# A change to a kernel

A Trainium2 kernel in Tile for eight cores. Each change is traced through the code before it is run; then its result is given, and at the end why.

## The inputs

From the reference program:

~~~python
kernel_name = 'mk_adj_preln_d2_adj_256_422be1'
~~~

The reference program's inputs, by name, type and shape, before any split over the cores:

~~~text
x: bfloat16 [64, 256, 256]
adj: bfloat16 [64, 256, 256]
L0_gnn_W: bfloat16 [256, 256]
L0_gnn_b: bfloat16 [256]
L1_gnn_w_se: bfloat16 [3, 256]
L1_gnn_b_se: bfloat16 [3]
L1_gnn_conv1_w: bfloat16 [256, 256, 1]
L1_gnn_bn1_g: bfloat16 [256]
L1_gnn_bn1_b: bfloat16 [256]
L1_gnn_bn1_m: bfloat16 [256]
L1_gnn_bn1_v: bfloat16 [256]
L1_gnn_conv2_w: bfloat16 [256, 256, 17]
L1_gnn_bn2_g: bfloat16 [256]
L1_gnn_bn2_b: bfloat16 [256]
L1_gnn_bn2_m: bfloat16 [256]
L1_gnn_bn2_v: bfloat16 [256]
L1_gnn_w_msg: bfloat16 [256, 256]
L1_gnn_b_msg: bfloat16 [256]
L1_gnn_w_ih: bfloat16 [768, 512]
L1_gnn_b_ih: bfloat16 [768]
L1_gnn_w_hh: bfloat16 [768, 256]
L1_gnn_b_hh: bfloat16 [768]
~~~

## The kernel

This version passes the check below. Lines that stand in the diff are not repeated here, as marked.

~~~python
from contextlib import ExitStack
import concourse.bass as bass
import concourse.tile as tile
from concourse import mybir
BF = mybir.dt.bfloat16
F32 = mybir.dt.float32
ACTF = mybir.ActivationFunctionType
ALU = mybir.AluOpType
AX = mybir.AxisListType
EPS = 1e-5
C8 = ("core_a", "core_b", "hbm")
NB = 8
def input_shard_spec():
    return {
        "x": (C8, None, None),
        "adj": (C8, None, None),
        "L1_gnn_conv2_w": ("core_a", "core_b", None),
        "L1_gnn_w_ih": ("hbm", ("core_a", "core_b")),
    }
def kernel(tc, ins, outs):
    nc = tc.nc
    out = outs[0]
# ... lines 23 to 30 stand in the diff
        ps = ctx.enter_context(tc.tile_pool(name="ps", bufs=8, space=bass.MemoryType.PSUM))
        def bank(dt=F32):
# ... lines 33 to 69 stand in the diff
        voff = {}
        r = 0
        for n in vec_names:
            a = ins[n]
            k = 1
            for s in a.shape:
# ... lines 76 to 118 stand in the diff
        hhT = cst.tile([128, 2, 6, 128], BF, name="hhT")
        def prep_small(w):
            bk = bank(BF)
            for ic in range(2):
                for oc in range(2):
                    nc.tensor.transpose(bk[:, ic * 256 + oc * 128: ic * 256 + oc * 128 + 128],
                                        wnat[:, w, oc, ic * 128:ic * 128 + 128], ident[:])
            nc.scalar.copy(wT[:, w].rearrange("p a b -> p (a b)"), bk[:, 0:512])
        def prep_gru():
            bk = bank(BF)
            for j in range(3):
                nc.tensor.transpose(bk[:, j * 128:j * 128 + 128], ihnat[:, j], ident[:])
            nc.scalar.copy(gmine[:].rearrange("p k o -> p (k o)"), bk[:, 0:384])
        def prep_hh():
            for c in range(2):
                bk = bank(BF)
# ... lines 135 to 151 stand in the diff
        def gw(k, gi, oc):
            j = gi * 2 + oc
            if k >= 4:
                return hhT[:, k - 4, j]
            return gall[:, 2 * k + j // 3, (j % 3) * 128:(j % 3) * 128 + 128]
        vc = cst.tile([128, 64], F32, name="vc")
        vd = cst.tile([128, 32], F32, name="vd")
        wse = cst.tile([128, 2, 3], BF, name="wse")
        BN1S, BN1B, BN2B, BR, BZ, BNI, BNH = 0, 2, 6, 8, 10, 12, 14
        def prep_vec():
            def V(n, i=0, k=2):
                o = voff["L1_gnn_" + n] + i
                return vc[:, o:o + k]
            bk = bank(BF)
            nc.tensor.transpose(bk[:, 0:64], vrow[:], ident[0:64, 0:64])
            nc.vector.tensor_copy(vc[:], bk[:, 0:64])
            nc.vector.tensor_copy(wse[:].rearrange("p c s -> p s c"), V("w_se", 0, 6).rearrange("p (s c) -> p s c", c=2))
# ... lines 169 to 196 stand in the diff
                    for t in range(2):
# ... lines 198 to 223 stand in the diff
                    og = pg[:, fc * 256:fc * 256 + 256]
                    lw = [u[:, 2 * i + mc, fc * 128:fc * 128 + 128] for mc in range(2)]
                    nc.tensor.matmul(og, lw[0], ats[p][:, i, 0], start=True, stop=False)
                    nc.tensor.matmul(og[:, 0:128], lw[0], ident[:], start=False, stop=False)
# ... lines 228 to 262 stand in the diff
        HW = 274
        hps = [cst.tile([128, 2, 2, HW], BF, name=f"hp{i}") for i in range(2)]
        Fs = [cst.tile([128, 4, 128], BF, name=f"F{i}") for i in range(2)]
        TAs = [cst.tile([128, 512], BF, name=f"TA{i}") for i in range(2)]
# ... lines 267 to 273 stand in the diff
                gp.memset(TAs[i][:], 0.0)
                gp.memset(TBs[i][:], 0.0)
        st4 = {}
        def conv1(p):
            hT, hp = hTs[p], hps[p % 2]
            for oc in range(2):
                b1 = bank()
                for ic in range(2):
                    nc.tensor.matmul(b1[:], wT[:, 1, ic, oc * 128:oc * 128 + 128], hT[:, ic].rearrange("p b t n -> p (b t n)"),
                                     start=(ic == 0), stop=(ic == 1))
                for b in range(2):
# ... lines 285 to 290 stand in the diff
            nc.vector.tensor_sub(Tv[0], hpv[:, :, 0:272], hpv[:, :, 2:274])
# ... lines 292 to 317 stand in the diff
            sq = wk.tile([128, 4, 1], F32, name="sq")
            nc.vector.tensor_copy(s[:], pss[:, 0:12].rearrange("p (j k) -> p j k", k=3))
            g = gp
            g.tensor_copy(Fp[:, :, 0:3], s[:])
            g.tensor_copy(Fp[:, :, 3:6], s[:])
            g.tensor_tensor(Fp[:, :, 6:9], s[:], Fp[:, :, 0:3], op=ALU.subtract)
            g.tensor_tensor(sq3[:], s[:], s[:], op=ALU.mult)
            g.tensor_tensor(sq[:], sq3[:, :, 0:1], sq3[:, :, 1:2], op=ALU.add)
            g.tensor_tensor(sq[:], sq[:], sq3[:, :, 2:3], op=ALU.add)
            g.tensor_copy(Fp[:, :, 9:10], sq[:])
            g.tensor_tensor(Fp[:, :, 10:11], sq[:], Fp[:, :, 9:10], op=ALU.subtract)
            g.tensor_tensor(Fp[:, :, 64:67], Fp[:, :, 0:3], Fp[:, :, 0:3], op=ALU.add)
# ... lines 330 to 345 stand in the diff
                    nc.tensor.matmul(pd[:, mt * 256:mt * 256 + 256], TA[:, i * 256 + mt * 128:i * 256 + mt * 128 + 128],
                                     TB[:, i * 256:i * 256 + 256], start=True, stop=True)
                A = wk.tile([128, 2, 256], BF, name="A")
                nc.scalar.activation(A[:].rearrange("p a b -> p (a b)"), pd[:], ACTF.Exp)
# ... lines 350 to 355 stand in the diff
                    for mt in range(2):
                        nc.tensor.matmul(pn[:, i * 256:i * 256 + 256], msg[:, 2 * i + mt, dc * 128:dc * 128 + 128], As[i][:, mt],
                                         start=(mt == 0), stop=(mt == 1))
                nc.scalar.copy(xn[:, dc], pn[:])
        def conv2(p):
            hT, T = hTs[p], st4[p, "T"]
            src = [(T[0], 0), (T[1], 0), (T[2], 0), (T[0], 1)]
# ... lines 363 to 372 stand in the diff
                            tt, off = src[k]
                            o0 = 3 * g + off
                            rhs = tt[:, ic, :, o0:o0 + 255:2]
                            nc.tensor.matmul(dst[k], c2w(g, k, ic, oc), rhs, start=first, stop=(k in (1, 2) and g == 5 and ic == 1))
# ... lines 377 to 461 stand in the diff
~~~

## The check

Each version is built for the chip and then run in the instruction-level simulator with its race detector on. The run must end, and the outputs must be finite and agree with the reference within bounds. A version can fail by a data race, a semaphore race, a deadlock, NaN or inf, wrong values, a read of memory that it has not written, or a refusal by the build. The simulator fills memory that was never written with NaN and refuses most reads of bytes that still belong to an earlier tile. Tile gives a tile its slot at its first write; tiles of one tag take their slots in the order in which the code first writes them, while other ready work may be reordered; a deadlock over slots is found when the kernel is built.

## Change 1, to the kernel above

~~~diff
--- before.py
+++ after.py
@@ -23,8 +23,10 @@
     x_d, adj_d = ins["x"], ins["adj"]
     groups = [list(range(8))]
     gp = nc.gpsimd
-    quad = gp.partition_id() // 4
-    half = nc.vector.partition_id() % 2
+    half = nc.scalar.partition_id() % 2
+    vq = nc.vector.partition_id()
+    vhalf = vq % 2
+    vquad = vq // 4
     with ExitStack() as ctx:
         cst = ctx.enter_context(tc.tile_pool(name="cst", bufs=1))
         wk = ctx.enter_context(tc.tile_pool(name="wk", bufs=2))
@@ -33,37 +35,47 @@
             n = 512 if dt == F32 else 1024
             return ps.tile([128, n], dt, name="bk", tag="bk")
         CW = 128 * 17
-        c2nat = cst.tile([128, 2 * CW], BF, name="c2nat")
-        nc.sync.dma_start(out=c2nat[:, 0:CW], in_=ins["L1_gnn_conv2_w"].rearrange("o i k -> o (i k)"))
+        c2nat = cst.tile([128, CW], BF, name="c2nat")
         x = cst.tile([128, NB, 2, 256], BF, name="x")
         adj = cst.tile([128, NB, 2, 256], BF, name="adj")
         wnat = cst.tile([128, 3, 2, 256], BF, name="wnat")
-        def load_pair(p):
-            sl = slice(2 * p, 2 * p + 2)
-            nc.scalar.dma_start(out=adj[:, sl].rearrange("p b t m -> p b (t m)"), in_=adj_d[sl].rearrange("b (p t) m -> p b (t m)", p=128))
-            nc.sync.dma_start(out=x[:, sl].rearrange("p b t m -> p b (t m)"), in_=x_d[sl].rearrange("b (p t) m -> p b (t m)", p=128))
-        load_pair(0)
-        bnown = cst.tile([128, 2], BF, name="bnown")
-        gp.dma_start(out=bnown[:, 0:1], in_=ins["L1_gnn_bn2_g"][bass.ds(quad * 128, 128)].unsqueeze(1))
-        gp.dma_start(out=bnown[:, 1:2], in_=ins["L1_gnn_bn2_v"][bass.ds(quad * 128, 128)].unsqueeze(1))
-        nc.scalar.dma_start(out=wnat[:, 0], in_=ins["L0_gnn_W"].rearrange("(t p) f -> p t f", p=128))
-        brow = cst.tile([1, 515], BF, name="brow")
-        nc.sync.dma_start(out=brow[:, 0:256], in_=ins["L0_gnn_b"][:].unsqueeze(0))
-        load_pair(1)
+        bnall = cst.tile([128, 2, 2], BF, name="bnall")
+        brow = cst.tile([128, 515], BF, name="brow")
         ihnat = cst.tile([128, 3, 128], BF, name="ihnat")
         hhnat = cst.tile([128, 6, 256], BF, name="hhnat")
-        nc.sync.dma_start(out=ihnat[:], in_=ins["L1_gnn_w_ih"].rearrange("(j p) i -> p j i", p=128))
+        vrow = cst.tile([64, 128], BF, name="vrow")
+        def load_adj(eng, p):
+            sl = slice(2 * p, 2 * p + 2)
+            eng.dma_start(out=adj[:, sl].rearrange("p b t m -> p b (t m)"), in_=adj_d[sl].rearrange("b (p t) m -> p b (t m)", p=128))
+        def load_x(eng, p):
+            sl = slice(2 * p, 2 * p + 2)
+            eng.dma_start(out=x[:, sl].rearrange("p b t m -> p b (t m)"), in_=x_d[sl].rearrange("b (p t) m -> p b (t m)", p=128))
+        nc.vector.memset(vrow[:], 0.0)
+        nc.vector.memset(brow[:], 0.0)
+        mhalf = cst.tile([128, 8], F32, name="mhalf")
+        nc.vector.memset(mhalf[:], -0.5)
+        sel = cst.tile([128, 2], F32, name="sel")
+        nc.vector.memset(sel[:, 0:1], 1.0)
+        nc.vector.memset(sel[:, 1:2], 0.0)
+        ones = cst.tile([128, 128], BF, name="ones")
+        nc.vector.memset(ones[:], 0.0)
+        nc.vector.memset(ones[0:1, :], 1.0)
         ident = cst.tile([128, 128], BF, name="ident")
         gp.memset(ident[:], 1.0)
         gp.affine_select(out=ident[:], in_=ident[:], compare_op=ALU.is_equal, fill=0.0,
                          base=0, pattern=[[-1, 128]], channel_multiplier=1)
-        ones = cst.tile([1, 128], BF, name="ones")
-        nc.vector.memset(ones[:], 1.0)
-        mhalf = cst.tile([128, 8], F32, name="mhalf")
-        nc.vector.memset(mhalf[:], -0.5)
-        nc.vector.memset(c2nat[:, CW:], 0.0)
-        vrow = cst.tile([64, 128], BF, name="vrow")
-        nc.vector.memset(vrow[:], 0.0)
+        load_adj(nc.scalar, 0)
+        load_x(nc.sync, 0)
+        nc.scalar.dma_start(out=c2nat[:], in_=ins["L1_gnn_conv2_w"].rearrange("o i k -> o (i k)"))
+        nc.sync.dma_start(out=bnall[:, 0], in_=ins["L1_gnn_bn2_g"].rearrange("(c p) -> p c", p=128))
+        nc.sync.dma_start(out=bnall[:, 1], in_=ins["L1_gnn_bn2_v"].rearrange("(c p) -> p c", p=128))
+        nc.sync.dma_start(out=wnat[:, 0], in_=ins["L0_gnn_W"].rearrange("(t p) f -> p t f", p=128))
+        load_adj(nc.scalar, 1)
+        load_x(nc.sync, 1)
+        nc.sync.dma_start(out=ihnat[:], in_=ins["L1_gnn_w_ih"].rearrange("(j p) i -> p j i", p=128))
+        nc.sync.dma_start(out=brow[0:1, 0:256], in_=ins["L0_gnn_b"][:].unsqueeze(0))
+        nc.sync.dma_start(out=wnat[:, 1], in_=ins["L1_gnn_conv1_w"].rearrange("(t p) f o -> p t (f o)", p=128))
+        nc.sync.dma_start(out=wnat[:, 2], in_=ins["L1_gnn_w_msg"].rearrange("(t p) f -> p t f", p=128))
         vec_names = ["L1_gnn_bn1_g", "L1_gnn_bn1_b", "L1_gnn_bn1_m", "L1_gnn_bn1_v",
                      "L1_gnn_bn2_g", "L1_gnn_bn2_b", "L1_gnn_bn2_m", "L1_gnn_bn2_v",
                      "L1_gnn_b_ih", "L1_gnn_b_hh", "L1_gnn_w_se"]
@@ -76,43 +88,47 @@
                 k *= s
             k //= 128
             v = a[:] if len(a.shape) == 1 else a[:, :].flatten()
-            gp.dma_start(out=vrow[r:r + k, :], in_=v.rearrange("(k p) -> k p", p=128))
+            nc.sync.dma_start(out=vrow[r:r + k, :], in_=v.rearrange("(k p) -> k p", p=128))
             voff[n] = r
             r += k
-        gp.dma_start(out=brow[:, 256:512], in_=ins["L1_gnn_b_msg"][:].unsqueeze(0))
-        gp.dma_start(out=brow[:, 512:515], in_=ins["L1_gnn_b_se"][:].unsqueeze(0))
-        nc.sync.dma_start(out=wnat[:, 1], in_=ins["L1_gnn_conv1_w"].rearrange("(t p) f o -> p t (f o)", p=128))
-        nc.sync.dma_start(out=wnat[:, 2], in_=ins["L1_gnn_w_msg"].rearrange("(t p) f -> p t f", p=128))
+        nc.sync.dma_start(out=brow[0:1, 256:512], in_=ins["L1_gnn_b_msg"][:].unsqueeze(0))
+        nc.sync.dma_start(out=brow[0:1, 512:515], in_=ins["L1_gnn_b_se"][:].unsqueeze(0))
         nc.sync.dma_start(out=hhnat[:], in_=ins["L1_gnn_w_hh"].rearrange("(j p) i -> p j i", p=128))
-        load_pair(2)
-        load_pair(3)
+        for p in (2, 3):
+            load_adj(nc.sync, p)
+            load_x(nc.sync, p)
         c2c = cst.tile([128, 9, 128], BF, name="c2c")
         sdiag = cst.tile([128, 128], BF, name="sdiag")
-        nident = cst.tile([128, 128], BF, name="nident")
         GG = cst.tile([128, 3, 3, 128], F32, name="GG")
         e02 = cst.tile([128, 3, 128], F32, name="e02")
         c2mine = cst.tile([128, 3, 4, 128], BF, name="c2mine")
         c2all = cst.tile([128, 8, 12 * 128], BF, name="c2all")
         pw = cst.tile([128, 8], F32, name="pw")
         pwo = cst.tile([128, 8], F32, name="pwo")
-        def c2cols(off):
-            return c2nat[:, bass.ds(off, CW)].rearrange("p (i k) -> p k i", k=17)
-        nc.vector.tensor_copy(c2c[:, 0:8], c2cols(half * 9)[:, 0:8])
-        nc.vector.tensor_copy(c2c[:, 8:9], c2cols(half * (CW - 8) + 8)[:, 0:1])
-        nc.vector.tensor_scalar(pw[:, 4:5], bnown[:, 1:2], EPS, None, op0=ALU.add)
-        gp.tensor_tensor(pwo[:, 4:5], pw[:, 4:5], mhalf[:, 4:5], op=ALU.pow)
-        nc.vector.tensor_mul(pwo[:, 5:6], bnown[:, 0:1], pwo[:, 4:5])
-        nc.vector.tensor_scalar(sdiag[:], ident[:], pwo[:, 5:6], 0.5, op0=ALU.mult, op1=ALU.mult)
-        for g in range(3):
-            bk = bank()
-            for j in range(3):
-                nc.tensor.matmul(bk[:, j * 128:j * 128 + 128], c2c[:, 3 * g + j], sdiag[:], start=True, stop=True)
-            nc.scalar.copy(GG[:, g].rearrange("p k o -> p (k o)"), bk[:, 0:384])
-        nc.vector.tensor_add(e02[:], GG[:, :, 0], GG[:, :, 2])
-        nc.vector.tensor_scalar(c2mine[:, :, 0], GG[:, :, 0], 2.0, None, op0=ALU.mult)
-        nc.vector.tensor_scalar(c2mine[:, :, 3], GG[:, :, 2], -2.0, None, op0=ALU.mult)
-        nc.vector.tensor_add(c2mine[:, :, 1], e02[:], GG[:, :, 1])
-        nc.vector.tensor_sub(c2mine[:, :, 2], e02[:], GG[:, :, 1])
+        c2v = c2nat[:].rearrange("p (i k) -> p k i", k=17)
+        bnown = cst.tile([128, 2], BF, name="bnown")
+        mk = cst.tile([128, 1], F32, name="mk")
+        def prep_c2a():
+            nc.scalar.copy(c2c[:, 0:8], c2v[:, bass.ds(half * 9, 8)])
+            nc.vector.tensor_copy(mk[:], sel[:, bass.ds(vhalf, 1)])
+            nc.vector.tensor_copy(bnown[:], bnall[:, :, bass.ds(vquad, 1)].rearrange("p a b -> p (a b)"))
+            nc.vector.tensor_scalar(pw[:, 4:5], bnown[:, 1:2], EPS, None, op0=ALU.add)
+            gp.tensor_tensor(pwo[:, 4:5], pw[:, 4:5], mhalf[:, 4:5], op=ALU.pow)
+        def prep_c2b():
+            nc.vector.tensor_scalar(c2c[:, 8:9], c2v[:, 8:9], mk[:], None, op0=ALU.mult)
+            nc.vector.tensor_mul(pwo[:, 5:6], bnown[:, 0:1], pwo[:, 4:5])
+            nc.vector.tensor_scalar(sdiag[:], ident[:], pwo[:, 5:6], 0.5, op0=ALU.mult, op1=ALU.mult)
+            for g in range(3):
+                bk = bank()
+                for j in range(3):
+                    nc.tensor.matmul(bk[:, j * 128:j * 128 + 128], c2c[:, 3 * g + j], sdiag[:], start=True, stop=True)
+                nc.scalar.copy(GG[:, g].rearrange("p k o -> p (k o)"), bk[:, 0:384])
+        def prep_c2c():
+            nc.vector.tensor_add(e02[:], GG[:, :, 0], GG[:, :, 2])
+            nc.vector.tensor_scalar(c2mine[:, :, 0], GG[:, :, 0], 2.0, None, op0=ALU.mult)
+            nc.vector.tensor_scalar(c2mine[:, :, 3], GG[:, :, 2], -2.0, None, op0=ALU.mult)
+            nc.vector.tensor_add(c2mine[:, :, 1], e02[:], GG[:, :, 1])
+            nc.vector.tensor_sub(c2mine[:, :, 2], e02[:], GG[:, :, 1])
         wT = cst.tile([128, 3, 2, 256], BF, name="wT")
         gmine = cst.tile([128, 3, 128], BF, name="gmine")
         gall = cst.tile([128, 8, 3 * 128], BF, name="gall")
@@ -135,17 +151,17 @@
                 for j in range(6):
                     nc.tensor.transpose(bk[:, j * 128:j * 128 + 128], hhnat[:, j, c * 128:c * 128 + 128], ident[:])
                 nc.scalar.copy(hhT[:, c].rearrange("p k o -> p (k o)"), bk[:, 0:768])
-        prep_small(0)
-        prep_gru()
         bbc = cst.tile([128, 256], F32, name="bbc")
-        pb = bank()
-        nc.tensor.matmul(pb[:, 0:256], ones[:], brow[:, 0:256], start=True, stop=True)
-        nc.scalar.copy(bbc[:], pb[:, 0:256])
-        with tc.collective(replica_groups=groups, shared_outs=[c2all[:], gall[:]], sems=2) as cc:
-            cc.remote_dma_broadcast_einops(c2all[:], c2mine[:].rearrange("p g k o -> p (g k o)"), remote_sem=cc.sems[0], repeat="R p f -> S p R f")
-            cc.remote_dma_broadcast_einops(gall[:], gmine[:].rearrange("p k o -> p (k o)"), remote_sem=cc.sems[1], repeat="R p f -> S p R f")
-            cc.wait_inc(cc.sems[0], 16, acquire=[c2all[:]])
-            cc.wait_inc(cc.sems[1], 16, acquire=[gall[:]])
+        def prep_bbc():
+            pb = bank()
+            nc.tensor.matmul(pb[:, 0:256], ones[:], brow[:, 0:256], start=True, stop=True)
+            nc.scalar.copy(bbc[:], pb[:, 0:256])
+        def exchange():
+            with tc.collective(replica_groups=groups, shared_outs=[c2all[:], gall[:]], sems=2) as cc:
+                cc.remote_dma_broadcast_einops(c2all[:], c2mine[:].rearrange("p g k o -> p (g k o)"), remote_sem=cc.sems[0], repeat="R p f -> S p R f")
+                cc.remote_dma_broadcast_einops(gall[:], gmine[:].rearrange("p k o -> p (k o)"), remote_sem=cc.sems[1], repeat="R p f -> S p R f")
+                cc.wait_inc(cc.sems[0], 16, acquire=[c2all[:]])
+                cc.wait_inc(cc.sems[1], 16, acquire=[gall[:]])
         def c2w(g, k, ic, oc):
             j = (g % 3) * 4 + k
             return c2all[:, 4 * oc + 2 * ic + g // 3, j * 128:j * 128 + 128]
@@ -169,28 +185,25 @@
             nc.vector.tensor_scalar(pw[:, 0:2], V("bn1_v"), EPS, None, op0=ALU.add)
             nc.vector.tensor_scalar(pw[:, 2:4], V("bn2_v"), EPS, None, op0=ALU.add)
             gp.tensor_tensor(pwo[:, 0:4], pw[:, 0:4], mhalf[:, 0:4], op=ALU.pow)
+            nc.vector.tensor_add(vd[:, 8:12], V("b_ih", 0, 4), V("b_hh", 0, 4))
+            nc.vector.tensor_scalar(vd[:, 8:12], vd[:, 8:12], 0.5, None, op0=ALU.mult)
+            nc.vector.tensor_copy(vd[:, 12:14], V("b_ih", 4))
+            nc.vector.tensor_copy(vd[:, 14:16], V("b_hh", 4))
+        def prep_vec2():
+            def V(n, i=0, k=2):
+                o = voff["L1_gnn_" + n] + i
+                return vc[:, o:o + k]
             nc.vector.tensor_mul(vd[:, 0:2], V("bn1_g"), pwo[:, 0:2])
             nc.vector.tensor_mul(vd[:, 4:6], V("bn2_g"), pwo[:, 2:4])
             nc.vector.tensor_mul(vd[:, 2:4], V("bn1_m"), vd[:, 0:2])
             nc.vector.tensor_mul(vd[:, 6:8], V("bn2_m"), vd[:, 4:6])
             nc.vector.tensor_sub(vd[:, 2:4], V("bn1_b"), vd[:, 2:4])
             nc.vector.tensor_sub(vd[:, 6:8], V("bn2_b"), vd[:, 6:8])
-            nc.vector.tensor_add(vd[:, 8:12], V("b_ih", 0, 4), V("b_hh", 0, 4))
-            nc.vector.tensor_scalar(vd[:, 8:12], vd[:, 8:12], 0.5, None, op0=ALU.mult)
-            nc.vector.tensor_copy(vd[:, 12:14], V("b_ih", 4))
-            nc.vector.tensor_copy(vd[:, 14:16], V("b_hh", 4))
-            nc.vector.tensor_scalar(nident[:], ident[:], -1.0, None, op0=ALU.mult)
         hTs = [cst.tile([128, 2, 2, 2, 128], BF, name=f"hT{p}") for p in range(4)]
         ats = [cst.tile([128, 2, 2, 256], BF, name=f"at{p}") for p in range(4)]
         dscs = [cst.tile([128, 12], F32, name=f"dsc{p}") for p in range(4)]
         us = {}
-        def s0(p):
-            mv = wk.tile([128, 4, 2], F32, name="mv")
-            q = wk.tile([128, 8], F32, name="q")
-            qo = wk.tile([128, 8], F32, name="qo")
-            msk = wk.tile([128, 4], F32, name="msk")
-            dsc = dscs[p]
-            u = us[p] = wk.tile([128, 4, 256], BF, name="u")
+        def s0t(p):
             pa = bank(BF)
             for i in range(2):
                 for mc in range(2):
@@ -198,26 +211,38 @@
                         o = i * 512 + mc * 256 + t * 128
                         nc.tensor.transpose(pa[:, o:o + 128], adj[:, 2 * p + i, t].rearrange("p (m c) -> p c m", c=2)[:, mc], ident[:])
             nc.scalar.copy(ats[p][:].rearrange("p i a b -> p (i a b)"), pa[:])
+        st0 = {}
+        def s0d(p):
+            mv = wk.tile([128, 4, 2], F32, name="mv")
+            q = wk.tile([128, 8], F32, name="q")
+            qo = wk.tile([128, 8], F32, name="qo")
+            msk = wk.tile([128, 4], F32, name="msk")
+            st0[p] = mv, qo, msk
             nc.vector.tensor_reduce(msk[:], adj[:, 2 * p:2 * p + 2].rearrange("p b t m -> p (b t) m"), AX.X, ALU.add)
             nc.vector.tensor_scalar(q[:, 4:8], msk[:], 1.0, 1e-37, op0=ALU.add, op1=ALU.max)
             nc.vector.tensor_scalar(msk[:], msk[:], 1.0, 0.0, op0=ALU.add, op1=ALU.is_gt)
+            gp.tensor_tensor(qo[:, 4:8], q[:, 4:8], mhalf[:, 4:8], op=ALU.pow)
+            sts = []
             for j in range(4):
                 st = wk.tile([128, 6], F32, name="st", bufs=8)
+                sts.append(st)
                 nc.vector.bn_stats(st[:], x[:, 2 * p + j // 2, j % 2])
-                nc.vector.bn_aggr(mv[:, j], st[:])
+            for j in range(4):
+                nc.vector.bn_aggr(mv[:, j], sts[j][:])
             nc.vector.tensor_scalar(q[:, 0:4], mv[:, :, 1], EPS, None, op0=ALU.add)
-            gp.tensor_tensor(qo[:], q[:], mhalf[:], op=ALU.pow)
+            gp.tensor_tensor(qo[:, 0:4], q[:, 0:4], mhalf[:, 0:4], op=ALU.pow)
+        def s0u(p):
+            mv, qo, msk = st0[p]
+            dsc = dscs[p]
+            u = us[p] = wk.tile([128, 4, 256], BF, name="u")
             nc.vector.tensor_mul(dsc[:, 0:4], qo[:, 4:8], msk[:])
             nc.vector.tensor_mul(dsc[:, 4:8], dsc[:, 0:4], qo[:, 0:4])
             nc.vector.scalar_tensor_tensor(dsc[:, 8:12], mv[:, :, 0], -1.0, dsc[:, 4:8], op0=ALU.mult, op1=ALU.mult)
             for j in range(4):
                 nc.scalar.activation(u[:, j], x[:, 2 * p + j // 2, j % 2], ACTF.Relu, bias=dsc[:, 8 + j:9 + j], scale=dsc[:, 4 + j:5 + j])
         mv2s = {}
-        def s2(p):
-            dsc, u = dscs[p], us[p]
-            mv2 = wk.tile([128, 4, 2], F32, name="mv2")
-            mv2s[p] = mv2
-            ags, pys = [], []
+        def s2a(p):
+            u = us[p]
             for i in range(2):
                 pg = bank()
                 for fc in range(2):
@@ -228,35 +253,48 @@
                     nc.tensor.matmul(og[:, 128:256], lw[1], ident[:], start=False, stop=False)
                     nc.tensor.matmul(og, lw[1], ats[p][:, i, 1], start=False, stop=True)
                 ag = wk.tile([128, 2, 256], BF, name="ag")
+                st0[p, "ag", i] = ag
                 nc.scalar.copy(ag[:].rearrange("p a b -> p (a b)"), pg[:])
-                ags.append(ag)
+        def s2y(p):
+            dsc = dscs[p]
+            mv2 = wk.tile([128, 4, 2], F32, name="mv2")
+            mv2s[p] = mv2
+            r2 = wk.tile([128, 4], F32, name="r2")
+            st0[p, "r2"] = r2
+            q2 = wk.tile([128, 4], F32, name="q2")
             for i in range(2):
                 b = 2 * p + i
                 py = bank()
                 w = wk.tile([128, 2, 256], BF, name="w")
+                ag = st0[p, "ag", i]
                 for t in range(2):
                     o = py[:, t * 256:t * 256 + 256]
                     for fc in range(2):
-                        nc.tensor.matmul(o, ags[i][:, fc, t * 128:t * 128 + 128], wT[:, 0, fc], start=(fc == 0), stop=(fc == 1))
+                        nc.tensor.matmul(o, ag[:, fc, t * 128:t * 128 + 128], wT[:, 0, fc], start=(fc == 0), stop=(fc == 1))
                 for t in range(2):
                     o = py[:, t * 256:t * 256 + 256]
                     nc.vector.scalar_tensor_tensor(w[:, t], o, dsc[:, 2 * i + t:2 * i + t + 1], bbc[:], op0=ALU.mult, op1=ALU.add)
                 nc.vector.scalar_tensor_tensor(x[:, b].rearrange("p t d -> p (t d)"), w[:].rearrange("p t d -> p (t d)"), 0.0,
                                                x[:, b].rearrange("p t d -> p (t d)"), op0=ALU.max, op1=ALU.add)
+                sts = []
                 for t in range(2):
                     st = wk.tile([128, 6], F32, name="st", bufs=8)
+                    sts.append(st)
                     nc.vector.bn_stats(st[:], x[:, b, t])
-                    nc.vector.bn_aggr(mv2[:, 2 * i + t], st[:])
-        def s3(p):
-            mv2 = mv2s[p]
-            q2 = wk.tile([128, 4], F32, name="q2")
-            r2 = wk.tile([128, 4], F32, name="r2")
-            nc.vector.tensor_scalar(q2[:], mv2[:, :, 1], EPS, None, op0=ALU.add)
-            gp.tensor_tensor(r2[:], q2[:], mhalf[:, 0:4], op=ALU.pow)
+                for t in range(2):
+                    nc.vector.bn_aggr(mv2[:, 2 * i + t], sts[t][:])
+                nc.vector.tensor_scalar(q2[:, 2 * i:2 * i + 2], mv2[:, 2 * i:2 * i + 2, 1], EPS, None, op0=ALU.add)
+                gp.tensor_tensor(r2[:, 2 * i:2 * i + 2], q2[:, 2 * i:2 * i + 2], mhalf[:, 0:2], op=ALU.pow)
+        def s3u(p):
+            mv2, r2 = mv2s[p], st0[p, "r2"]
+            for j in range(4):
+                u2 = wk.tile([128, 256], BF, name="u2", bufs=4)
+                st0[p, "u2", j] = u2
+                nc.vector.tensor_scalar(u2[:], x[:, 2 * p + j // 2, j % 2], mv2[:, j, 0:1], r2[:, j:j + 1], op0=ALU.subtract, op1=ALU.mult)
+        def s3t(p):
             pt = bank(BF)
             for j in range(4):
-                u2 = wk.tile([128, 256], BF, name="u2", bufs=4)
-                nc.vector.tensor_scalar(u2[:], x[:, 2 * p + j // 2, j % 2], mv2[:, j, 0:1], r2[:, j:j + 1], op0=ALU.subtract, op1=ALU.mult)
+                u2 = st0[p, "u2", j]
                 for dc in range(2):
                     nc.tensor.transpose(pt[:, dc * 512 + j * 128: dc * 512 + j * 128 + 128], u2[:, dc * 128:dc * 128 + 128], ident[:])
             nc.scalar.activation(hTs[p][:].rearrange("p a b t n -> p (a b t n)"), pt[:], ACTF.Relu)
@@ -267,7 +305,8 @@
         TBs = [cst.tile([128, 512], BF, name=f"TB{i}") for i in range(2)]
         def prep_l1():
             for i in range(2):
-                gp.memset(hps[i][:], 0.0)
+                gp.memset(hps[i][:, :, :, 0:8], 0.0)
+                gp.memset(hps[i][:, :, :, 264:HW], 0.0)
                 gp.memset(Fs[i][:], 0.0)
                 gp.memset(Fs[i][:, :, 11:13], 1.0)
                 gp.memset(Fs[i][:, :, 64 + 9:64 + 11], -1.0)
@@ -285,6 +324,8 @@
                     nc.scalar.activation(hp[:, oc, b, 8:264].rearrange("p (n t) -> p t n", t=2),
                                          b1[:, b * 256:b * 256 + 256].rearrange("p (t n) -> p t n", t=2), ACTF.Relu,
                                          bias=vd[:, BN1B + oc:BN1B + oc + 1], scale=vd[:, BN1S + oc:BN1S + oc + 1])
+        def c1T(p):
+            hp = hps[p % 2]
             T = [wk.tile([128, 2, 2, 272], BF, name=f"T{k}") for k in range(3)]
             hpv = hp[:].rearrange("p c b n -> p (c b) n")
             Tv = [t[:].rearrange("p c b n -> p (c b) n") for t in T]
@@ -292,26 +333,16 @@
             nc.vector.tensor_add(Tv[1], hpv[:, :, 1:273], hpv[:, :, 2:274])
             gp.tensor_tensor(Tv[2], hpv[:, :, 2:274], hpv[:, :, 1:273], op=ALU.subtract)
             st4[p, "T"] = T
-        def msgs(p):
+        def m_s(p):
             hT = hTs[p]
             def tok(dc, j):
                 return hT[:, dc, j // 2, j % 2]
-            msg = wk.tile([128, 4, 256], BF, name="msg")
-            st4[p, "msg"] = msg
             pss = bank()
             for j in range(4):
                 o = pss[:, j * 3:j * 3 + 3]
                 for dc in range(2):
                     nc.tensor.matmul(o, tok(dc, j), wse[:, dc], start=(dc == 0), stop=False)
                 nc.tensor.matmul(o, ones[:], brow[:, 512:515], start=False, stop=True)
-            for i in range(2):
-                pm = bank()
-                for t in range(2):
-                    o = pm[:, t * 256:t * 256 + 256]
-                    for dc in range(2):
-                        nc.tensor.matmul(o, tok(dc, 2 * i + t), wT[:, 2, dc], start=(dc == 0), stop=False)
-                    nc.tensor.matmul(o, ones[:], brow[:, 256:512], start=False, stop=True)
-                nc.scalar.activation(msg[:, 2 * i:2 * i + 2].rearrange("p a b -> p (a b)"), pm[:], ACTF.Relu)
             Fp, TA, TB = Fs[p % 2], TAs[p % 2], TBs[p % 2]
             s = wk.tile([128, 4, 3], F32, name="s")
             sq3 = wk.tile([128, 4, 3], F32, name="sq3")
@@ -330,16 +361,30 @@
             g.tensor_tensor(Fp[:, :, 67:70], Fp[:, :, 6:9], Fp[:, :, 6:9], op=ALU.add)
             g.tensor_tensor(Fp[:, :, 70:73], Fp[:, :, 0:3], Fp[:, :, 0:3], op=ALU.add)
             g.tensor_scalar(Fp[:, :, 75:77], Fp[:, :, 9:11], -1.0, 1.0, op0=ALU.mult, op1=ALU.mult)
+        def m_m(p):
+            hT = hTs[p]
+            def tok(dc, j):
+                return hT[:, dc, j // 2, j % 2]
+            msg = wk.tile([128, 4, 256], BF, name="msg")
+            st4[p, "msg"] = msg
+            for i in range(2):
+                pm = bank()
+                for t in range(2):
+                    o = pm[:, t * 256:t * 256 + 256]
+                    for dc in range(2):
+                        nc.tensor.matmul(o, tok(dc, 2 * i + t), wT[:, 2, dc], start=(dc == 0), stop=False)
+                    nc.tensor.matmul(o, ones[:], brow[:, 256:512], start=False, stop=True)
+                nc.scalar.activation(msg[:, 2 * i:2 * i + 2].rearrange("p a b -> p (a b)"), pm[:], ACTF.Relu)
+        def m_t(p):
+            Fp, TA, TB = Fs[p % 2], TAs[p % 2], TBs[p % 2]
             pf = bank(BF)
             for j in range(4):
                 nc.tensor.transpose(pf[:, j * 128:j * 128 + 128], Fp[:, j], ident[:])
             nc.vector.tensor_copy(TA[0:64, :], pf[0:64, 0:512])
             nc.vector.tensor_copy(TB[0:64, :], pf[64:128, 0:512])
-        def nmp(p):
-            TA, TB, msg = TAs[p % 2], TBs[p % 2], st4[p, "msg"]
-            xn = wk.tile([128, 2, 512], BF, name="xn")
-            st4[p, "xn"] = xn
-            As = []
+        def nd(p):
+            TA, TB = TAs[p % 2], TBs[p % 2]
+            As = st4[p, "A"] = []
             for i in range(2):
                 pd = bank()
                 for mt in range(2):
@@ -350,6 +395,10 @@
                 nc.vector.tensor_mul(A[:].rearrange("p a b -> p (a b)"), A[:].rearrange("p a b -> p (a b)"),
                                      ats[p][:, i].rearrange("p a b -> p (a b)"))
                 As.append(A)
+        def nx(p):
+            msg, As = st4[p, "msg"], st4[p, "A"]
+            xn = wk.tile([128, 2, 512], BF, name="xn")
+            st4[p, "xn"] = xn
             for dc in range(2):
                 pn = bank()
                 for i in range(2):
@@ -363,10 +412,11 @@
             xc = wk.tile([128, 2, 2, 2, 128], BF, name="xc")
             st4[p, "xc"] = xc
             for oc in range(2):
-                M, E = bank(), bank()
+                M = bank()
+                E = bank()
                 Ev = E[:].rearrange("p (b t n) -> p t b n", b=2, t=2)
                 dst = [Ev[:, 0], M[:, 0:256].rearrange("p (b n) -> p b n", b=2), M[:, 256:512].rearrange("p (b n) -> p b n", b=2), Ev[:, 1]]
-                for k in (1, 2, 0, 3):
+                def plane(k):
                     first = True
                     for g in range(6):
                         for ic in range(2):
@@ -377,85 +427,141 @@
                             first = False
                     if k in (0, 3):
                         nc.tensor.matmul(dst[k], ident[:], hT[:, oc, :, k // 3], start=False, stop=True)
+                plane(1)
+                plane(2)
                 S1 = wk.tile([128, 256], F32, name="S1")
                 ab = wk.tile([128, 2, 2, 128], F32, name="ab")
                 nc.scalar.activation(S1[:], M[:, 0:256], ACTF.Identity, bias=vd[:, BN2B + oc:BN2B + oc + 1])
                 S1v = S1[:].rearrange("p (b n) -> p b n", b=2)
                 nc.vector.tensor_add(ab[:, :, 0], dst[2], S1v)
                 nc.vector.tensor_sub(ab[:, :, 1], S1v, dst[2])
+                yield
+                plane(0)
+                plane(3)
                 y = xc[:, oc].rearrange("p b t n -> p (b t n)")
                 nc.vector.tensor_add(y, E[:], ab[:].rearrange("p b t n -> p (b t n)"))
                 nc.vector.tensor_scalar(y, y, 0.0, None, op0=ALU.max)
-        def gates(p):
+                yield
+        def gates(p, lo=0, hi=512):
             hT, xn, xc = hTs[p], st4[p, "xn"], st4[p, "xc"]
-            f = wk.tile([128, 2, 4, 128], BF, name="f")
-            fl = lambda a: a.rearrange("p b t n -> p (b t n)")
-            rhs = [xn[:, 0], xn[:, 1], fl(xc[:, 0]), fl(xc[:, 1]), fl(hT[:, 0]), fl(hT[:, 1])]
+            if lo == 0:
+                st4[p, "f"] = wk.tile([128, 2, 512], BF, name="f")
+            f = st4[p, "f"]
+            n = hi - lo
+            fl = lambda a: a.rearrange("p b t n -> p (b t n)")[:, lo:hi]
+            rhs = [xn[:, 0, lo:hi], xn[:, 1, lo:hi], fl(xc[:, 0]), fl(xc[:, 1]), fl(hT[:, 0]), fl(hT[:, 1])]
             kix = [2, 3, 0, 1, 4, 5]
             for oc in range(2):
                 def gate(gi, ks):
                     bk = bank()
-                    for n, k in enumerate(ks):
-                        nc.tensor.matmul(bk[:], gw(kix[k], gi, oc), rhs[k], start=(n == 0), stop=(n == len(ks) - 1))
-                    return bk
+                    for m, k in enumerate(ks):
+                        nc.tensor.matmul(bk[:, 0:n], gw(kix[k], gi, oc), rhs[k], start=(m == 0), stop=(m == len(ks) - 1))
+                    return bk[:, 0:n]
+                rt = wk.tile([128, 512], BF, name="rt")[:, 0:n]
+                zt = wk.tile([128, 512], BF, name="zt")[:, 0:n]
+                nt = wk.tile([128, 512], BF, name="nt")[:, 0:n]
+                t1 = wk.tile([128, 512], F32, name="t1")[:, 0:n]
+                d1 = wk.tile([128, 512], BF, name="d1")[:, 0:n]
+                ph = gate(2, [4, 5])
                 pr = gate(0, [4, 5, 0, 1, 2, 3])
-                ph = gate(2, [4, 5])
+                nc.scalar.activation(rt, pr, ACTF.Tanh, bias=vd[:, BR + oc:BR + oc + 1], scale=0.5)
+                nc.vector.tensor_scalar(rt, rt, 0.5, 0.5, op0=ALU.mult, op1=ALU.add)
+                nc.vector.scalar_tensor_tensor(t1, ph, vd[:, BNH + oc:BNH + oc + 1], rt, op0=ALU.add, op1=ALU.mult)
+                yield
                 pi = gate(2, [0, 1, 2, 3])
+                nc.vector.tensor_add(t1, pi, t1)
+                nc.scalar.activation(nt, t1, ACTF.Tanh, bias=vd[:, BNI + oc:BNI + oc + 1])
+                yield
                 pz = gate(1, [4, 5, 0, 1, 2, 3])
-                rt = wk.tile([128, 512], BF, name="rt")
-                zt = wk.tile([128, 512], BF, name="zt")
-                nt = wk.tile([128, 512], BF, name="nt")
-                t1 = wk.tile([128, 512], F32, name="t1")
-                d1 = wk.tile([128, 512], BF, name="d1")
-                nc.scalar.activation(rt[:], pr[:], ACTF.Tanh, bias=vd[:, BR + oc:BR + oc + 1], scale=0.5)
-                nc.vector.tensor_scalar(rt[:], rt[:], 0.5, 0.5, op0=ALU.mult, op1=ALU.add)
-                nc.vector.scalar_tensor_tensor(t1[:], ph[:], vd[:, BNH + oc:BNH + oc + 1], rt[:], op0=ALU.add, op1=ALU.mult)
-                nc.vector.tensor_add(t1[:], pi[:], t1[:])
-                nc.scalar.activation(nt[:], t1[:], ACTF.Tanh, bias=vd[:, BNI + oc:BNI + oc + 1])
-                nc.scalar.activation(zt[:], pz[:], ACTF.Tanh, bias=vd[:, BZ + oc:BZ + oc + 1], scale=0.5)
-                nc.vector.tensor_scalar(zt[:], zt[:], 0.5, 0.5, op0=ALU.mult, op1=ALU.add)
-                nc.vector.tensor_sub(d1[:], fl(hT[:, oc]), nt[:])
-                nc.vector.tensor_mul(d1[:], d1[:], zt[:])
-                nc.vector.tensor_add(f[:, oc].rearrange("p j n -> p (j n)"), nt[:], d1[:])
-            every = wk.tile([128, 2, 8, 512], BF, name="every")
-            with tc.collective(replica_groups=groups, shared_outs=[every[:]], sems=2) as cc:
-                for i in range(2):
-                    b = 2 * p + i
-                    po = bank(BF)
-                    om = wk.tile([128, 2, 256], BF, name="om", bufs=3)
-                    for t in range(2):
-                        for dc in range(2):
-                            nc.tensor.transpose(po[:, t * 256 + dc * 128:t * 256 + dc * 128 + 128], f[:, dc, 2 * i + t], ident[:])
-                    nc.vector.tensor_add(om[:].rearrange("p t d -> p (t d)"), po[:, 0:512], x[:, b].rearrange("p t d -> p (t d)"))
-                    cc.remote_dma_broadcast_einops(every[:, i], om[:].rearrange("p t d -> p (t d)"), remote_sem=cc.sems[i],
-                                                   repeat="R p f -> S p R f")
-                    cc.wait_inc(cc.sems[i], 16, acquire=[every[:, i]])
-            for i in range(2):
-                nc.sync.dma_start(out=outv[2 * p + i], in_=every[:, i])
+                nc.scalar.activation(zt, pz, ACTF.Tanh, bias=vd[:, BZ + oc:BZ + oc + 1], scale=0.5)
+                nc.vector.tensor_sub(d1, fl(hT[:, oc]), nt)
+                nc.vector.tensor_scalar(zt, zt, 0.5, 0.5, op0=ALU.mult, op1=ALU.add)
+                nc.vector.tensor_mul(d1, d1, zt)
+                nc.vector.tensor_add(f[:, oc, lo:hi], nt, d1)
+                yield
         outv = out.rearrange("(r i) (p t) d -> i p r (t d)", r=8, p=128)
-        s0(0)
-        s0(1)
-        s2(0)
-        prep_small(1)
-        prep_small(2)
-        prep_vec()
-        prep_l1()
-        s3(0)
-        conv1(0)
-        s0(2)
-        s2(1)
-        msgs(0)
-        s3(1)
-        prep_hh()
-        s0(3)
-        nmp(0)
-        for p in range(4):
-            conv2(p)
-            if p + 1 < 4:
-                conv1(p + 1)
-                msgs(p + 1)
-                nmp(p + 1)
-            if p + 2 < 4:
-                s2(p + 2)
-                s3(p + 2)
-            gates(p)
+        def outp(p, i):
+            b = 2 * p + i
+            f = st4[p, "f"]
+            po = bank(BF)
+            om = wk.tile([128, 2, 256], BF, name="om")
+            every = wk.tile([128, 8, 512], BF, name="every", bufs=4)
+            for t in range(2):
+                for dc in range(2):
+                    o = (2 * i + t) * 128
+                    nc.tensor.transpose(po[:, t * 256 + dc * 128:t * 256 + dc * 128 + 128], f[:, dc, o:o + 128], ident[:])
+            nc.vector.tensor_add(om[:].rearrange("p t d -> p (t d)"), po[:, 0:512], x[:, b].rearrange("p t d -> p (t d)"))
+            with tc.collective(replica_groups=groups, shared_outs=[every[:]], sems=1) as cc:
+                cc.remote_dma_broadcast_einops(every[:], om[:].rearrange("p t d -> p (t d)"), remote_sem=cc.sems[0],
+                                               repeat="R p f -> S p R f")
+                cc.wait_inc(cc.sems[0], 16, acquire=[every[:]])
+            nc.sync.dma_start(out=outv[b], in_=every[:])
+        ET = mybir.EngineType
+        with tc.manual_schedule(engines={ET.PE, ET.DVE, ET.Activation}):
+            s0t(0)
+            prep_c2a()
+            s0d(0)
+            prep_c2b()
+            prep_c2c()
+            s0u(0)
+            prep_small(0)
+            prep_gru()
+            exchange()
+            s2a(0)
+            prep_bbc()
+            s2y(0)
+            s0t(1)
+            prep_small(1)
+            s3u(0)
+            s3t(0)
+            prep_vec()
+            s0d(1)
+            prep_vec2()
+            conv1(0)
+            c1T(0)
+            prep_small(2)
+            prep_l1()
+            m_s(0)
+            m_m(0)
+            s0u(1)
+            prep_hh()
+            for p in range(4):
+                q = p + 1
+                def steps():
+                    nxt = q < 4
+                    nn = q + 1 < 4
+                    if p == 0:
+                        yield lambda: (m_t(0), s2a(1))
+                        yield lambda: (nd(0), s2y(1))
+                        yield lambda: (nx(0), s0t(2), s0d(2))
+                        yield lambda: (s3u(1), s3t(1))
+                    elif nxt:
+                        yield lambda: (outp(p - 1, 0), s2a(q))
+                        yield lambda: (outp(p - 1, 1), s2y(q))
+                        yield lambda: (s0t(q + 1), s0d(q + 1)) if nn else None
+                        yield lambda: (s3u(q), s3t(q))
+                    else:
+                        yield lambda: outp(p - 1, 0)
+                        yield lambda: outp(p - 1, 1)
+                        yield lambda: None
+                        yield lambda: None
+                    if nxt:
+                        yield lambda: (conv1(q), m_s(q))
+                        yield lambda: (c1T(q), m_m(q))
+                        yield lambda: s0u(q + 1) if nn else None
+                        yield lambda: m_t(q)
+                        yield lambda: nd(q)
+                        yield lambda: nx(q)
+                st = steps()
+                for _ in conv2(p):
+                    next(st)()
+                if p < 3:
+                    for _ in gates(p):
+                        next(st)()
+                else:
+                    for _ in gates(p, 0, 256):
+                        pass
+                    for k, _ in enumerate(gates(p, 256, 512)):
+                        if k == 1:
+                            outp(p, 0)
+                    outp(p, 1)
~~~

### Trace

1. Hunks in order.
 - Top: `quad` on Pool goes. `half` moves to the scalar engine, and `vhalf` and `vquad` are added on the vector engine.
 - Loads: `c2nat` shrinks to `CW` columns. `bnall`, `sel` and a 128-row `ones` and `brow` appear, and the DMAs move to other queues.
 - Conv2 weight prep: split into `prep_c2a/b/c`, with `mk` as the tap mask.
 - `prep_bbc` and `exchange` become functions. `prep_vec` is split, and `nident` goes.
 - `s0`, `s2`, `s3` split into `s0t/s0d/s0u`, `s2a/s2y`, `s3u/s3t`, using tags `u`, `ag`, `st`, `u2`, `mv`.
 - `prep_l1`: the full memset of `hps[i]` becomes two edge memsets.
 - `conv1` splits off `c1T`. `msgs` and `nmp` become `m_s`, `m_m`, `m_t`, `nd`, `nx`.
 - `conv2` and `gates` become generators, `outp` holds one collective per batch, and the driver runs under `tc.manual_schedule` for PE, DVE and Activation.

2. Tap selection. `c2v[:, bass.ds(half * 9, 8)]` covers taps 0..7 for half 0 and 9..16 for half 1, and 9+8=17 is the extent, so it is in bounds. Tap slot 8 is `c2v[:, 8:9]` times `mk`, where `sel` is 1.0 in column 0 and 0.0 in column 1. Half 0 keeps tap 8 and half 1 gets zero, which is what the old zero padding gave. The values agree.

3. BN slice. `bnall` is loaded as `(c p) -> p c`, so column c holds channels 128c..128c+127. `bass.ds(vquad, 1)` with vquad = id // 4 picks the same 128 channels as the old `quad * 128`. `bnown[:, 0:1]` is g and `1:2` is v, as before. The load moves 2-byte runs, which is slow, but nothing printed makes it wrong.

4. Bias rows. Do the 128-row `ones` and `brow` add anything? `brow` is zeroed over 128 rows and DMAs fill row 0 only; `ones` is zeroed and then row 0 is set to 1.0. The product is row 0 alone, and all 515 columns are written.

5. Generator counts. `conv2` yields twice per `oc`, so 4. `gates` yields three times per `oc`, so 6. For p=0 the steps are 4+6=10. For p=1,2 they are again 4+6. For p=3 there are 4, and the split gates call none. No `next(st)` runs out. In the split, `gates(3, 0, 256)` fills `f[:, :, 0:256]` before `outp(3, 0)` reads offsets 0..255, and `outp(3, 1)` follows the second half.

6. Slots. `u` (2): `s0u(0)`, `s2a(0)`, `s0u(1)`, then `s0u(2)` reuses slot 0 after `s2a(0)` has read it. `ag` (2): two are written in `s2a(p)` and read in `s2y(p)` before `s2a(p+1)`. `st0` tiles `mv`, `qo`, `msk` (2): `s0d(2)` comes after `s0u(0)`. `xn` (2): `nx(q)` runs on the last yield of `gates(p)`, while xn(p) holds the other slot. `T0..T2` (2): `c1T(q)` writes the other slot while `conv2(p)` has finished. `every` with `bufs=4` is 4 × 8 KiB = 32 KiB, the same as the old two of 16 KiB. No wait points forward.

7. PSUM banks, 8 slots. In `conv2`, `E` takes its slot at `plane(0)`, its first write, after the step's banks (`pf`, two `pg` for p=0). `M` frees after `ab` is written. In `gates`, `ph`, `pr`, `pi`, `pz` are read soon after they are written. The in-order PE always finds a bank released by reads already placed earlier. In `M`, plane 1 ends before plane 2 opens; in `E`, plane 0 closes with the `ident` matmul before plane 3's start. By the Trainium skill's PSUM page a start clears written-bits over the bank but not data, so the finished plane stays intact.

8. Halo of `hps`. The buffer is `[128, 2, 2, 274]`. `conv1` writes `hp[:, oc, b, 8:264]` only. Who writes columns 0..7 and 264..273? Only `gp.memset(hps[i][:, :, :, 0:8], 0.0)` and `gp.memset(hps[i][:, :, :, 264:HW], 0.0)` in `prep_l1`. `hps` sits in `cst` under its own name, so nothing earlier fills it.

9. Who reads them first? The driver runs `conv1(0)`, `c1T(0)`, `prep_small(2)`, `prep_l1()`. `c1T(0)` issues `nc.vector.tensor_sub(Tv[0], hpv[:, :, 0:272], hpv[:, :, 2:274])`, an add over 1..273 and a Pool subtract over 1..273. These read columns 0..7 and 264..273 of `hps[0]`, and the memsets stand later in the code. Formerly `prep_l1()` stood before `conv1(0)`.

10. Could Pool, which is not in the manual set, run the memsets early? Dependencies follow code order: a memset after a read of the same bytes is a write-after-read and is held behind the readers. The order therefore makes the read see unwritten bytes on every schedule. `hps[1]` is safe, since `conv1(1)` and `c1T(1)` come after `prep_l1`; pair 2 finds `hps[0]` cleared.

11. Does it reach the result? `conv2(0)` reads `tt[:, ic, :, o0:o0 + 255:2]` with o0 from 0 to 16. For g=0, `T[1]` from column 0 uses hp columns 1 and 2, which are unwritten. What those columns hold would enter the accumulation, and through it `xc`, the gates, and output pair 0. So the bad bytes are consumed.

12. Other first-use checks. `Fs`, `TAs`, `TBs` are cleared in `prep_l1` before `m_s(0)` and `m_t(0)`. `vd` columns 0..7 come from `prep_vec2` before `conv1(0)`. `wT[:, 1]` comes from `prep_small(1)` before it, and `wT[:, 2]` before `m_m(0)`. `hhT` precedes the gates. These hold.

13. Weighing: the one certain fault is the read of `hps[0]`'s halo in `c1T(0)` ahead of its memset. It is met at that vector instruction, before any output. It could be reported as NaN instead, since the fill is NaN, but the read of never-written memory comes first. No build refusal or deadlock was found ahead of it. Forecast: failure by the unwritten read, with NaN as the second naming.

Verdict before the run: it reads memory that it has not written, or goes out of bounds (chance of passing: 4 in 100).

### Result

The version read memory that it had not written, or went out of bounds.

~~~text
concourse.bass_interp.WorkerFailure: Worker process crashed during simulation: 1 (exit code 1), 2 (exit code 1), 3 (exit code 1), 7 (exit code 1), 8 (exit code 1)
Worker 1 raised RuntimeError: Attempt to read data for sbuf tensor hp0_189 (id: 49) accessed memory that's partially uninitialized
(The other workers' errors are in this exception's `raised`, and on stderr.)
~~~

## Trying a fix

Steps 8 to 11 found this fault. The tensor `hp0_189` in the message is `hps[0]`, and "partially uninitialized" fits a buffer in which `conv1(0)` has filled only columns 8 to 263 before `c1T(0)` reads 0 to 273. The repair restores the order of `prep_l1()`.

~~~diff
--- before.py
+++ after.py
@@ -518,8 +518,8 @@
             s0d(1)
             prep_vec2()
+            prep_l1()
             conv1(0)
             c1T(0)
             prep_small(2)
-            prep_l1()
             m_s(0)
             m_m(0)
~~~

With `prep_l1()` ahead of `conv1(0)`, the edge memsets of 8 and 10 columns and the 256 columns from `conv1` cover all 274 before `c1T(0)` reads them. The moved calls are Pool memsets of tiles with their own slots, so no space or slot count changes. Risk remains that later code, above all the collectives under the manual schedule, holds a fault that the first one hid; the slot and generator counts argue against it. Chance of passing: 86 in 100.

The patched version passed the check.

The patched version passed, so the run confirms that the edge memsets had to stand before `c1T(0)`; it was not run on a chip. The patch cures the fault: the columns are written before they are read, and the split of `conv1` and the edge-only memsets stay. It gives up only the late place of `prep_l1()`. Any place in the driver ahead of `c1T(0)` would order these memsets the same way.

## Why change 1 failed

The deciding rule comes from the way Tile tracks accesses: dependencies follow the order in which the code issues them, so a memset placed after a read of the same bytes waits for that read and cannot supply it. Before the change `prep_l1()` stood ahead of `conv1(0)` and cleared the whole of `hps[i]`.

A chip would be harmed too (not run): those columns are the convolution's zero padding, and `conv2(0)` consumes them through `T`, so whatever SBUF held would enter the result for pair 0.

The trace in hindsight. Steps 8 to 10 decided it: the writers of the edge columns, their first reader, and the dependency that holds the memsets back.

The result settles step 13's doubt whether NaN or the unwritten read is reported first. Step 7's bank argument was asserted without counting all eight slots; the crash came during simulation, so the build found no slot deadlock, and the patched version ran to its end.

To carry over. When setup calls are reordered, or a full clear of a padded buffer is cut down to its edges, list who writes the padding and check that each such write precedes the first read of its bytes in code order.
